# A change to a kernel

A Trainium2 kernel in raw Bass. Each change is traced through the code before it is run; then its result is given, and at the end why.

## The inputs

From the reference program:

~~~python
kernel_name = 'mk_xattn_ffn_d4_seqx_r8_213d5e'
~~~

The reference program's inputs, by name, type and shape:

~~~text
x: float32 [32, 64, 128]
ctx_1024: float32 [32, 64, 128]
mask_SxS2_ff0: float32 [64, 64]
L0_xattn_Lx: float32 [16, 128, 64]
L0_xattn_Ly: float32 [16, 128, 64]
L0_xattn_Lo: float32 [1, 16, 1, 64]
L0_xattn_Tx: float32 [16, 128, 64]
L0_xattn_Ty: float32 [16, 128, 64]
L0_xattn_To0: float32 [1, 16, 1, 64]
L0_xattn_To1: float32 [1, 1, 128]
L0_ffn_Wqkv: float32 [6, 128, 3072]
L0_ffn_q_scale: float32 [6, 64]
L0_ffn_k_scale: float32 [6, 64]
L0_ffn_Wo: float32 [6, 1024, 128]
L0_ffn_ln_g: float32 [6, 128]
L0_ffn_ln_b: float32 [6, 128]
L0_ffn_W1: float32 [6, 128, 682]
L0_ffn_b1: float32 [6, 682]
L0_ffn_W2: float32 [6, 341, 128]
L0_ffn_b2: float32 [6, 128]
L1_xattn_w_q: float32 [128, 128]
L1_xattn_b_q: float32 [128]
L1_xattn_w_k: float32 [128, 128]
L1_xattn_b_k: float32 [128]
L1_xattn_w_v: float32 [128, 128]
L1_xattn_b_v: float32 [128]
L1_xattn_w_out: float32 [128, 128]
L1_xattn_b_out: float32 [128]
L1_ffn_weight: float8_e4m3fn [128, 128]
L1_ffn_weight_scale: float32 []
L1_ffn_bias: float32 [128]
L2_xattn_Wq: float32 [128, 128]
L2_xattn_Wk: float32 [128, 128]
L2_xattn_Wv: float32 [128, 128]
L2_xattn_Wo: float32 [128, 128]
L2_xattn_bo: float32 [128]
L2_ffn_Wfc_s: float32 [128, 512]
L2_ffn_bfc_s: float32 [512]
L2_ffn_Wproj_s: float32 [512, 128]
L2_ffn_bproj_s: float32 [128]
L2_ffn_Wr: float32 [128, 8]
L2_ffn_Wfc: float32 [8, 128, 512]
L2_ffn_bfc: float32 [8, 512]
L2_ffn_Wproj: float32 [8, 512, 128]
L2_ffn_bproj: float32 [8, 128]
L3_xattn_Wq: float32 [128, 128]
L3_xattn_bq: float32 [128]
L3_xattn_Wk: float32 [128, 128]
L3_xattn_bk: float32 [128]
L3_xattn_Wv: float32 [128, 128]
L3_xattn_bv: float32 [128]
L3_xattn_Wo: float32 [128, 128]
L3_xattn_bo: float32 [128]
L3_ffn_Wp: float32 [128, 128]
L3_ffn_sim_matrix: float32 [8, 128]
L3_ffn_temperature: float32 []
L3_ffn_W1: float32 [8, 128, 512]
L3_ffn_b1: float32 [8, 512]
L3_ffn_W2: float32 [8, 512, 128]
L3_ffn_b2: float32 [8, 128]
~~~

## The kernel

This version passes the check below. Parts that the changes do not touch are left out, as marked.

~~~python
from contextlib import ExitStack
import numpy as np
import concourse.bass as bass
from concourse import mybir
F32 = mybir.dt.float32
BF16 = mybir.dt.bfloat16
I32 = mybir.dt.int32
ALU = mybir.AluOpType
ACT = mybir.ActivationFunctionType
AX = mybir.AxisListType
P = 128
SEQ = 64
TILES = 16
HEADS, HD = 16, 64
PAIRS = HEADS // 2
DEPTH = 6
# ... lines 17 to 23 left out
def build(nc, a, out):
    ctx = ExitStack()
    with ctx:
# ... lines 27 to 32 left out
        def sem(name, first=0):
# ... lines 34 to 46 left out
        k.stats = sb("stats", [P, 2, 6])
        k.mv = sb("mv", [P, 2, 2])
        k.rstd = sb("rstd", [P, 2, 1])
        k.normed = sb("normed", [P, 2, P])
# ... lines 51 to 54 left out
        k.logit = sb("logit", [P, 2, HEADS, SEQ])
        k.prob = sb("prob", [P, 2, HEADS, SEQ])
        k.probT = sb("probT", [P, PAIRS, P])
        k.oT = sb("oT", [P, PAIRS, P])
        k.top = sb("top", [P, 2, HEADS])
        k.den = sb("den", [P, 2, HEADS])
        k.rden = sb("rden", [P, 2, HEADS])
        k.w0 = pb("w0", [P, 1024])
        k.w1 = pb("w1", [P, 1024])
        k.w2 = pb("w2", [P, 1024])
        k.pt = pb("pt", [P, 512])
        k.py = pb("py", [P, 512])
# ... lines 67 to 102 left out
        k.s_cols = sb("s_cols", [P, 3, 3])
# ... lines 104 to 107 left out
        k.s_rows = sb("s_rows", [P, P])
        k.s_oT = sb("s_oT", [P, P])
# ... lines 110 to 168 left out
        k.s_psum = sem("s_psum", PHANTOM)
        k.masked = sem("masked", PHANTOM)
        k.top_ready = sem("top_ready", PHANTOM)
        k.shifted = sem("shifted", PHANTOM)
# ... lines 173 to 176 left out
        k.pT_psum = sem("pT_psum", PHANTOM)
        k.pT_ready = sem("pT_ready", PHANTOM)
        k.o_psum = sem("o_psum", PHANTOM)
        k.oT_ready = sem("oT_ready", PHANTOM)
        k.y_psum = sem("y_psum", PHANTOM)
        k.updated = sem("updated", PHANTOM)
        k.ctx_loaded = [sem("ctx_even"), sem("ctx_odd")]
        k.norm = Names()
        k.norm.stat = sem("norm_stat", PHANTOM)
        k.norm.mv = sem("norm_mv", PHANTOM)
        k.norm.eps = sem("norm_eps", PHANTOM)
        k.norm.rstd = sem("norm_rstd", PHANTOM)
        k.norm.normed = sem("norm_normed", PHANTOM)
# ... lines 190 to 239 left out
        k.d.s_psum = sem("small_s_psum", PHANTOM)
        k.d.top = sem("small_top", PHANTOM)
        k.d.shifted = sem("small_shifted", PHANTOM)
        k.d.exp = sem("small_exp", PHANTOM)
        k.d.den = sem("small_den", PHANTOM)
        k.d.rden = sem("small_rden", PHANTOM)
        k.d.pT_psum = sem("small_pT_psum", PHANTOM)
        k.d.pT_ready = sem("small_pT_ready", PHANTOM)
        k.d.o_psum = sem("small_o_psum", PHANTOM)
        k.d.rows = sem("small_rows", PHANTOM)
        k.d.o_turned = sem("small_o_turned", PHANTOM)
        k.d.oT_ready = sem("small_oT_ready", PHANTOM)
        k.d.y_psum = sem("small_y_psum", PHANTOM)
        k.d.updated = sem("small_updated", PHANTOM)
# ... lines 254 to 267 left out
        for n in (2, 3):
# ... lines 269 to 272 left out
            e.logits = sem(f"experts{n}_logits")
            e.below = sem(f"experts{n}_below")
            e.exp = sem(f"experts{n}_exp")
# ... lines 276 to 303 left out
        def _(sp):
            sync_program(nc, sp, k, a, out)
        @block.tensor
        def _(pe):
            tensor_program(nc, pe, k)
        @block.scalar
        def _(act):
            scalar_program(nc, act, k)
        @block.vector
        def _(dve):
            vector_program(nc, dve, k)
        @block.gpsimd
        def _(pool):
# ... lines 317 to 319 left out
def steps(eng, first, step):
    with eng.Fori(1, TILES - 2, 2) as t:
        step(first + t, 1, t)
        step(first + t + 1, 0, t + 1)
    step(first + (TILES - 1), 1, TILES - 1)
def tile(ap, t):
    return ap[:, t, :] if isinstance(t, int) else ap[:, bass.ds(t, 1), :].rearrange("p a n -> p (a n)")
def cross0_tensor(pe, k, first):
    def front(T, s):
        pe.wait_ge(k.norm.normed, T + 1)
        pe.wait_ge(k.xT_ready, T)
        pe.transpose(k.pt[:, 0:P], k.normed[:, s, :], k.ident[:, :]).then_inc(k.xT_psum, 1)
        pe.wait_ge(k.xT_ready, T + 1)
        pe.wait_ge(k.oT_ready, T - 1)
        for h in range(PAIRS):
            mm = pe.matmul(k.w0[:, h * P:(h + 1) * P], k.a_ly[:, h * P:(h + 1) * P], k.xT[:, s, :],
                           start=True, stop=True)
        mm.then_inc(k.q_psum, 1)
        pe.wait_ge(k.ctx_loaded[s], 8 * (T - s - first) + 16)
        pe.wait_ge(k.masked, T)
        for h in range(PAIRS):
            mm = pe.matmul(k.w1[:, h * P:(h + 1) * P], k.a_lx[:, h * P:(h + 1) * P], k.ctxT[:, s, :],
                           start=True, stop=True)
        mm.then_inc(k.k_psum, 1)
        pe.wait_ge(k.pT_ready, T - 1)
        for b in range(2):
            for p in range(2):
                mm = pe.matmul(k.w2[64 * p:64 * p + 64, 512 * b:512 * b + 512],
                               k.ctxT[:, s, 64 * b:64 * b + 64], k.a_tx[:, p, :], start=True, stop=True)
        mm.then_inc(k.v_psum, 1)
    def step(T, s, t):
        front(T, s)
        attend_tail_tensor(pe, k, T - 1, 1 - s, k.a_ty, k.a_to1, k.qT_ready)
        wait_apart(pe, k, k.qT_ready, T + 1)
        pe.wait_ge(k.kT_ready, T + 1)
        scores_tensor(pe, k, s)
# ... lines 356 to 361 left out
def wait_apart(eng, k, s, value):
    if not isinstance(value, int):
        eng.to_reg(value)
    eng.wait_ge(k.consts, 5)
    eng.wait_ge(s, value)
# ... lines 367 to 370 left out
def scores_tensor(pe, k, s):
# ... lines 372 to 378 left out
    mm.then_inc(k.s_psum, 1)
def attend_tail_tensor(pe, k, T, s, w_out, b_out, w0_free, ahead=1):
    pe.wait_ge(k.prob_ready, T + 1)
    pe.wait_ge(k.v_ready, T + 1 + ahead)
    for h in range(PAIRS):
        mm = pe.transpose(k.w2[:, h * P:(h + 1) * P], k.prob[:, s, 2 * h:2 * h + 2, :].rearrange("p a m -> p (a m)"), k.ident[:, :])
    mm.then_inc(k.pT_psum, 1)
    wait_apart(pe, k, k.pT_ready, T + 1)
    pe.wait_ge(w0_free, T + 1 + ahead)
# ... lines 388 to 394 left out
    mm.then_inc(k.o_psum, 1)
    pe.wait_ge(k.oT_ready, T + 1)
    pe.wait_ge(k.updated, T)
# ... lines 398 to 402 left out
    mm.then_inc(k.y_psum, 1)
def cross0_scalar(act, k, first):
    def front(T, s):
        act.wait_ge(k.xT_psum, T + 1)
        act.copy(k.xT[:, s, :], k.pt[:, 0:P]).then_inc(k.xT_ready, 1)
    def fill(T, s):
        act.wait_ge(k.k_psum, T + 1)
        act.copy(k.kT[:, s, :, :], k.w1[:, :]).then_inc(k.kT_ready, 1)
        act.wait_ge(k.v_psum, T + 1)
        act.copy(k.v2[:, s, :, :], k.w2[:, :]).then_inc(k.v_ready, 1)
    def step(T, s, t):
        front(T, s)
        exp_scalar(act, k, T - 1, 1 - s, 0.125)
        fill(T, s)
        probT_scalar(act, k, T - 1)
# ... lines 418 to 422 left out
def exp_scalar(act, k, T, s, scale):
    act.wait_ge(k.shifted, T + 1)
    act.activation(k.prob[:, s, :, :], k.logit[:, s, :, :], ACT.Exp, scale=scale).then_inc(k.exp_ready, 1)
def probT_scalar(act, k, T):
    act.wait_ge(k.pT_psum, T + 1)
    act.wait_ge(k.o_psum, T)
    act.copy(k.probT[:, :, :], k.w2[:, :]).then_inc(k.pT_ready, 1)
def softmax_shift_vector(dve, k, T, s, mask):
    dve.wait_ge(k.s_psum, T + 1)
    flat = k.logit[:, s, :, :]
    dve.tensor_tensor(flat.rearrange("p (h a) m -> p a h m", a=2),
                      k.w1[:, :].rearrange("p (a h m) -> p a h m", a=2, m=SEQ),
                      mask[:, None, None, :].broadcast_to([P, 2, PAIRS, SEQ]), ALU.add).then_inc(k.masked, 1)
    dve.wait_ge(k.masked, T + 1)
    dve.tensor_reduce(k.top[:, s, :], flat, AX.X, ALU.max).then_inc(k.top_ready, 1)
    dve.wait_ge(k.top_ready, T + 1)
    dve.tensor_tensor(flat, flat, k.top[:, s, :, None].broadcast_to([P, HEADS, SEQ]),
                      ALU.subtract).then_inc(k.shifted, 1)
def softmax_sum_vector(dve, k, T, s):
    dve.wait_ge(k.exp_ready, T + 1)
    dve.tensor_reduce(k.den[:, s, :], k.prob[:, s, :, :], AX.X,
                      ALU.add).then_inc(k.den_ready, 1)
    dve.wait_ge(k.den_ready, T + 1)
    dve.reciprocal(k.rden[:, s, :], k.den[:, s, :]).then_inc(k.rden_ready, 1)
def softmax_scale_gpsimd(pool, k, T, s):
    pool.wait_ge(k.rden_ready, T + 1)
    flat = k.prob[:, s, :, :]
    pool.tensor_tensor(flat, flat, k.rden[:, s, :, None].broadcast_to([P, HEADS, SEQ]),
                       ALU.mult).then_inc(k.prob_ready, 1)
def stats_vector(dve, k, n, T, s, rows):
    dve.bn_stats(k.stats[:, s, :], rows).then_inc(n.stat, 1)
    wait_apart(dve, k, n.stat, T + 1)
    dve.bn_aggr(k.mv[:, s, :], k.stats[:, s, :]).then_inc(n.mv, 1)
def normalise_vector(dve, k, n, T, s, rows, to):
    dve.wait_ge(n.rstd, T + 1)
    return dve.tensor_scalar(to, rows, k.mv[:, s, 0:1], k.rstd[:, s, :], ALU.subtract, ALU.mult)
def rstd_gpsimd(pool, k, n, T, s):
    pool.wait_ge(n.mv, T + 1)
    pool.tensor_tensor(k.rstd[:, s, :], k.mv[:, s, 1:2], k.eps[:, 0:1], ALU.add).then_inc(n.eps, 1)
    pool.wait_ge(n.eps, T + 1)
    pool.tensor_tensor(k.rstd[:, s, :], k.rstd[:, s, :], k.power[:, 0:1], ALU.pow).then_inc(n.rstd, 1)
def cross0_vector(dve, k, first):
    def norm(T, s, t):
        rows = tile(k.x, t)
        stats_vector(dve, k, k.norm, T, s, rows)
        dve.wait_ge(k.xT_psum, T - 1)
        normalise_vector(dve, k, k.norm, T, s, rows, k.normed[:, s, :]).then_inc(k.norm.normed, 1)
    def q_bias(T, s):
        dve.wait_ge(k.q_psum, T + 1)
        dve.tensor_tensor(k.qT[:, s, :, :], k.w0[:, :].rearrange("p (h n) -> p h n", n=P),
                          k.a_lo[:, :, None].broadcast_to([P, PAIRS, P]), ALU.add).then_inc(k.qT_ready, 1)
    def tail(T, t):
        dve.wait_ge(k.o_psum, T + 1)
        dve.wait_ge(k.y_psum, T)
        dve.tensor_tensor(k.oT[:, :, :], k.w0[:, :].rearrange("p (h n) -> p h n", n=P),
                          k.a_to0[:, :, None].broadcast_to([P, PAIRS, P]), ALU.add).then_inc(k.oT_ready, 1)
        dve.wait_ge(k.y_psum, T + 1)
        dve.tensor_tensor(tile(k.x, t), tile(k.x, t), k.py[:, 0:P], ALU.add).then_inc(k.updated, 1)
    def step(T, s, t):
        norm(T, s, t)
        softmax_shift_vector(dve, k, T - 1, 1 - s, k.a_mask)
        q_bias(T, s)
        softmax_sum_vector(dve, k, T - 1, 1 - s)
        tail(T - 1, t - 1)
# ... lines 487 to 489 left out
    last = first + TILES - 1
# ... lines 491 to 493 left out
def cross0_gpsimd(pool, k, first):
    def step(T, s, t):
        rstd_gpsimd(pool, k, k.norm, T, s)
        softmax_scale_gpsimd(pool, k, T - 1, 1 - s)
# ... lines 498 to 500 left out
def fresh_vector(dve, k, n):
# ... lines 502 to 508 left out
    for t in range(TILES):
        last = dve.tensor_scalar(k.y[:, t, :], k.x[:, t, :], k.mv4[:, t, 0:1], k.rstd4[:, t:t + 1],
                                 ALU.subtract, ALU.mult)
    last.then_inc(k.all_normed, 1)
def fresh_gpsimd(pool, k, n):
    pool.wait_ge(k.all_mv, n)
    pool.tensor_tensor(k.rstd4[:, :], k.mv4[:, :, 1], k.eps[:, 0:1].broadcast_to([P, TILES]),
                       ALU.add).then_inc(k.all_eps, 1)
# ... lines 517 to 520 left out
def local_steps(eng, first, step):
    def single(i):
        step(first + i, i % 2, i, [0 <= i + n < TILES for n in (2, 1, 0, -1, -2, -3)])
# ... lines 524 to 531 left out
def local_tensor(pe, k, first):
    def step(T, s, t, has):
        _, after, this, before, before2, before3 = has
# ... lines 535 to 544 left out
        if before:
            if before3:
                wait_apart(pe, k, k.oT_ready, T - 2)
# ... lines 548 to 557 left out
        if this:
            if before2:
                pe.wait_ge(k.shifted, T - 1)
# ... lines 561 to 566 left out
        if before3:
            pe.wait_ge(k.oT_ready, T - 2)
            pe.wait_ge(k.updated, T - 3)
# ... lines 570 to 580 left out
        if before2:
# ... lines 582 to 587 left out
            mm.then_inc(k.pT_psum, 1)
        if before:
            if this:
                pe.wait_ge(k.k_turned, T + 1)
            else:
                pe.wait_ge(k.shifted, T - 1)
# ... lines 594 to 598 left out
        if before2:
            wait_apart(pe, k, k.pT_ready, T - 1)
# ... lines 601 to 608 left out
            mm.then_inc(k.o_psum, 1)
        if before3:
            rows(range(PAIRS // 2, PAIRS)).then_inc(k.y_psum, 1)
        if before:
# ... lines 613 to 627 left out
            mm.then_inc(k.s_psum, 1)
    def rows(pairs):
        for h in pairs:
            mm = pe.matmul(k.py[:, 0:P], k.oT[:, h, :], k.b_wo[:, h, :], start=(h == 0), stop=(h == PAIRS - 1))
        return mm
# ... lines 633 to 640 left out
def local_scalar(act, k, first, qfirst):
    def copy_y(T, s, t):
        act.copy(k.ytile[:, s, :], tile(k.y, t)).then_inc(k.y_copied, 1)
    def shift(T, s):
        act.wait_ge(k.xT_psum, T + 1)
        act.copy(k.sT[0:64, s, :], k.pt[0:64, 0:P])
        act.copy(k.sT[64:P, s, :].rearrange("p (b n) -> p b n", b=2)[:, :, 1:SEQ],
                 k.pt[64:P, 0:P].rearrange("p (b n) -> p b n", b=2)[:, :, 0:SEQ - 1]).then_inc(k.half_shifted, 1)
    def step(T, s, t, has):
        after2, after, this, before, before2, _ = has
        if before2:
            for half, (shifted, ready) in enumerate(((k.low_shifted, k.low_exp), (k.shifted, k.exp_ready))):
                heads = slice(8 * half, 8 * half + 8)
                act.wait_ge(shifted, T - 1)
                act.activation(k.prob[:, s, heads, :], k.logit[:, s, heads, :], ACT.Exp, scale=8.0).then_inc(ready, 1)
        if this:
            act.wait_ge(k.q_psum, T + 1)
            act.wait_ge(k.q_norm2, T)
            act.activation(k.sq[:, 0, :, :], k.w0[:, :], ACT.Square).then_inc(k.q_squared, 1)
        if this:
            act.wait_ge(k.k_psum, T + 1)
            act.wait_ge(k.k_norm2, T)
            act.activation(k.sq[:, 1, :, :], k.w1[:, :], ACT.Square).then_inc(k.k_squared, 1)
        if before:
            act.wait_ge(k.v_psum, T)
            act.copy(k.v2[:, 1 - s, :, :], k.w2[:, :]).then_inc(k.v_ready, 1)
        if before:
            act.wait_ge(k.qT_psum, T)
            act.copy(k.qT[:, 1 - s, :, :], k.w0[:, :]).then_inc(k.qT_ready, 1)
        if before2:
            act.wait_ge(k.pT_psum, T - 1)
            act.copy(k.probT[:, :, :], k.w2[:, :]).then_inc(k.pT_ready, 1)
        if before:
            act.wait_ge(k.kT_psum, T)
            act.copy(k.kT[:, 1 - s, :, :], k.w1[:, :]).then_inc(k.kT_ready, 1)
        if after:
            shift(T + 1, 1 - s)
        if after2:
            copy_y(T + 2, s, t + 2)
        if before2:
            act.wait_ge(k.o_psum, T - 1)
            act.wait_ge(k.y_psum, T - 2)
            act.copy(k.oT[:, :, :], k.w2[:, :]).then_inc(k.oT_ready, 1)
# ... lines 684 to 690 left out
def local_vector(dve, k, first):
    def rotate(T, s, i, w, turned, squared, transposed, added):
# ... lines 693 to 699 left out
        for to, of in ((slice(0, half), slice(half, HD)), (slice(half, HD), slice(0, half))):
            last = dve.tensor_tensor(k.turned[:, i, :, to], heads[:, :, of],
                                     k.rot[:, 2 * i + 1, None, to].broadcast_to([P, HEADS, half]), ALU.mult)
        last.then_inc(turned, 1)
    def reciprocal_norms(T, s):
# ... lines 705 to 711 left out
        dve.tensor_scalar(r.bitcast(I32), m.bitcast(I32), -0.5, float(0x5f3759df), ALU.mult,
                          ALU.add).then_inc(k.newton_step, 1)
        for n in range(3):
            dve.wait_ge(k.newton_step, T * NEWTON + (2 + 3 * n))
            dve.tensor_tensor(u, r, r, ALU.mult).then_inc(k.newton_step, 1)
            dve.wait_ge(k.newton_step, T * NEWTON + (3 + 3 * n))
            dve.scalar_tensor_tensor(out=u, in0=u, scalar=-0.5, in1=m, op0=ALU.mult,
                                     op1=ALU.mult).then_inc(k.newton_step, 1)
            dve.wait_ge(k.newton_step, T * NEWTON + (4 + 3 * n))
            dve.scalar_tensor_tensor(out=r, in0=u, scalar=1.5, in1=r, op0=ALU.add,
                                     op1=ALU.mult).then_inc(k.newton_step, 1)
    def step(T, s, t, has):
        _, _, this, _, before2, before3 = has
        if before2:
            scores = k.w1[:, :].rearrange("p (a h m) -> p h a m", a=2, m=SEQ)
            by_pair = (lambda ap: ap.rearrange("p (h a) m -> p h a m", a=2) if len(ap.shape) == 3
                       else ap.rearrange("p (h a) -> p h a", a=2))
            dve.wait_ge(k.s_psum, T - 1)
            dve.tensor_reduce(by_pair(k.top[:, s, :]), scores, AX.X, ALU.max).then_inc(k.top_ready, 1)
            dve.wait_ge(k.top_ready, T - 1)
            for half, shifted in enumerate((k.low_shifted, k.shifted)):
                heads, pairs = slice(8 * half, 8 * half + 8), slice(4 * half, 4 * half + 4)
                dve.tensor_tensor(by_pair(k.logit[:, s, heads, :]), scores[:, pairs, :, :],
                                  by_pair(k.top[:, s, heads])[:, :, :, None].broadcast_to([P, PAIRS // 2, 2, SEQ]),
                                  ALU.subtract).then_inc(shifted, 1)
            for half, ready in enumerate((k.low_exp, k.exp_ready)):
                heads = slice(8 * half, 8 * half + 8)
                dve.wait_ge(ready, T - 1)
                last = dve.tensor_reduce(k.den[:, s, heads], k.prob[:, s, heads, :], AX.X, ALU.add)
            last.then_inc(k.den_ready, 1)
            dve.wait_ge(k.den_ready, T - 1)
            dve.reciprocal(k.rden[:, s, :], k.den[:, s, :]).then_inc(k.rden_ready, 1)
        if this:
            rotate(T, s, 0, k.w0, k.q_turned, k.q_squared, k.qT_psum, k.q_added)
            rotate(T, s, 1, k.w1, k.k_turned, k.k_squared, k.kT_psum, k.k_added)
            for i, norm2 in enumerate((k.q_norm2, k.k_norm2)):
                dve.tensor_reduce(k.norm2[:, i, :], k.sq[:, i, :, :], AX.X, ALU.add).then_inc(norm2, 1)
            reciprocal_norms(T, s)
        if before3:
            dve.wait_ge(k.y_psum, T - 2)
            dve.tensor_tensor(tile(k.y, t - 3), tile(k.y, t - 3), k.py[:, 0:P], ALU.add).then_inc(k.updated, 1)
    dve.wait_ge(k.b_loaded, B_LOADS * (first - PHANTOM))
    dve.tensor_tensor(k.rot[:, :, :].rearrange("p a d -> p (a d)"), k.rope[:, :], k.b_scales[:, :],
                      ALU.mult).then_inc(k.rot_ready, 1)
    dve.wait_ge(k.rot_ready, (first - PHANTOM) // TILES)
    local_steps(dve, first, step)
def local_gpsimd(pool, k, first):
    def norm(T, s, i, added, final):
        pool.wait_ge(added, T + 1)
        pool.tensor_tensor(k.straights[s][:, i, :, :], k.straights[s][:, i, :, :],
                           k.rnorms[:, s, i, :, None].broadcast_to([P, HEADS, HD]), ALU.mult).then_inc(final, 1)
    def add(T, s, i, turned, added):
        pool.wait_ge(turned, T + 1)
        pool.tensor_tensor(k.straights[s][:, i, :, :], k.straights[s][:, i, :, :], k.turned[:, i, :, :],
                           ALU.add).then_inc(added, 1)
    def step(T, s, t, has):
        _, _, this, before, before2, _ = has
        if before:
            pool.wait_ge(k.newton_step, T * NEWTON)
            norm(T - 1, 1 - s, 0, k.q_added, k.q_final)
            norm(T - 1, 1 - s, 1, k.k_added, k.k_final)
        if before2:
            softmax_scale_gpsimd(pool, k, T - 2, s)
        if this:
            add(T, s, 0, k.q_turned, k.q_added)
            add(T, s, 1, k.k_turned, k.k_added)
    local_steps(pool, first, step)
QUADS = TILES // 4
def gated_tensor(pe, k, first, qfirst):
    def front(Q, q, s):
        pe.wait_ge(k.xnT_ready, Q)
        pe.matmul(k.pt[:, 0:256].rearrange("p (j d) -> p j d", j=4), k.shift[:, :], k.y[:, 4 * q:4 * q + 4, 64:P],
                  start=True, stop=True).then_inc(k.sh_psum, 1)
        pe.wait_ge(k.quad_normed, Q + 1)
        pe.wait_ge(k.xs_high, Q + 1)
        for j in range(4):
            mm = pe.transpose(k.pt[:, j * P:(j + 1) * P], k.xs[:, s, j, :], k.ident[:, :])
        mm.then_inc(k.quad_turned, 1)
    def hidden(Q, s):
        pe.wait_ge(k.xnT_ready, Q + 1)
        for c, (at, n) in enumerate(CHUNKS):
            w = (k.w0, k.w1, k.w2)[c]
# ... lines 794 to 797 left out
    def output(Q):
        pe.wait_ge(k.y_done, Q)
        pe.wait_ge(k.hid_ready, 3 * Q + 3)
        for j in range(4):
            for c, (at, n) in enumerate(CHUNKS):
                pe.matmul(k.py[:, j * P:(j + 1) * P], k.hid[0:n, c, j * P:(j + 1) * P], k.c_w2[0:n, c, :],
                          start=(c == 0), stop=False)
            mm = pe.matmul(k.py[:, j * P:(j + 1) * P], k.ones[0:1, :], k.c_b2[0:1, :], start=False, stop=True)
        mm.then_inc(k.out_psum, 1)
    pe.wait_ge(k.c_loaded, C_LOADS * (first - PHANTOM))
    pe.wait_ge(k.updated, first + TILES)
    front(qfirst, 0, 0)
    for q in range(QUADS):
        if q + 1 < QUADS:
            front(qfirst + (q + 1), q + 1, (q + 1) % 2)
        hidden(qfirst + q, q % 2)
        output(qfirst + q)
def gated_scalar(act, k, first, qfirst):
    def front(Q, q, s):
        act.wait_ge(k.quad_turned, Q - 1)
        act.copy(k.xs[:, s, :, 0:64], k.y[:, 4 * q:4 * q + 4, 0:64]).then_inc(k.xs_low, 1)
        act.wait_ge(k.sh_psum, Q + 1)
        act.copy(k.xs[:, s, :, 64:P], k.pt[:, 0:256].rearrange("p (j d) -> p j d", j=4)).then_inc(k.xs_high, 1)
    def gelu(Q):
        for c, (at, n) in enumerate(CHUNKS):
            act.wait_ge(k.hid_psum, 3 * Q + (c + 1))
            act.wait_ge(k.hid_ready, 3 * Q + (c - 2))
            act.activation(k.gate[0:n, c, :], (k.w0, k.w1, k.w2)[c][0:n, 0:512], ACT.Gelu,
                           bias=k.c_cols[0:n, 5 + c:6 + c]).then_inc(k.gated, 1)
    act.wait_ge(k.updated, first + TILES)
    act.wait_ge(k.c_loaded, C_LOADS * (first - PHANTOM))
    front(qfirst, 0, 0)
    for q in range(QUADS):
        if q + 1 < QUADS:
            front(qfirst + (q + 1), q + 1, (q + 1) % 2)
        gelu(qfirst + q)
def gated_vector(dve, k, first, qfirst):
    def front(Q, q, s):
        dve.wait_ge(k.xs_low, Q + 1)
        dve.wait_ge(k.xs_high, Q + 1)
        for j in range(4):
            last = dve.bn_stats(k.stats4[:, 4 * s + j, :], k.xs[:, s, j, :])
        last.then_inc(k.quad_stat, 1)
        wait_apart(dve, k, k.quad_stat, Q + 1)
        for j in range(4):
            last = dve.bn_aggr(k.mv4[:, 4 * s + j, :], k.stats4[:, 4 * s + j, :])
        last.then_inc(k.quad_mv, 1)
        dve.wait_ge(k.quad_rstd, Q + 1)
        for j in range(4):
            last = dve.tensor_scalar(k.xs[:, s, j, :], k.xs[:, s, j, :], k.mv4[:, 4 * s + j, 0:1],
                                     k.rstd4[:, 4 * s + j:4 * s + j + 1], ALU.subtract, ALU.mult)
        last.then_inc(k.quad_normed, 1)
        dve.wait_ge(k.quad_turned, Q + 1)
        dve.tensor_scalar(k.xnT[:, s, :], k.pt[:, :], k.c_cols[:, 0:1], k.c_cols[:, 1:2],
                          ALU.mult, ALU.add).then_inc(k.xnT_ready, 1)
    def hidden(Q):
        for c, (at, n) in enumerate(CHUNKS):
            dve.wait_ge(k.gated, 3 * Q + (c + 1))
            dve.wait_ge(k.out_psum, Q)
            dve.scalar_tensor_tensor(out=k.hid[0:n, c, :], in0=(k.w0, k.w1, k.w2)[c][0:n, 512:1024],
                                     scalar=k.c_cols[0:n, 2 + c:3 + c], in1=k.gate[0:n, c, :],
                                     op0=ALU.add, op1=ALU.mult).then_inc(k.hid_ready, 1)
    def output(Q, q):
        dve.wait_ge(k.out_psum, Q + 1)
        rows = k.y[:, 4 * q:4 * q + 4, :].rearrange("p j n -> p (j n)")
        dve.tensor_tensor(rows, rows, k.py[:, :], ALU.add).then_inc(k.y_done, 1)
    dve.wait_ge(k.c_loaded, C_LOADS * (first - PHANTOM))
    front(qfirst, 0, 0)
    for q in range(QUADS):
        if q + 1 < QUADS:
            front(qfirst + (q + 1), q + 1, (q + 1) % 2)
        hidden(qfirst + q)
        output(qfirst + q, q)
def gated_gpsimd(pool, k, first, qfirst):
    for q in range(QUADS):
        Q, s = qfirst + q, q % 2
        r = k.rstd4[:, 4 * s:4 * s + 4]
        pool.wait_ge(k.quad_mv, Q + 1)
# ... lines 876 to 881 stand in the diff
        pe.wait_ge(k.norm.normed, T + (TILES + 1))
        pe.wait_ge(d.v_ready, T)
        pe.transpose(k.pt[:, 0:P], k.normed[:, s, :], k.ident[:, :]).then_inc(d.xT_psum, 1)
        pe.wait_ge(k.ctx_loaded[s], 8 * (T - s - first) + (16 + 128 * (n + 1)))
        pe.wait_ge(d.oT_ready, T - 1)
        pe.matmul(k.w0[:, 512:512 + P], k.s_w[:, n, 1, :], k.ctxT[:, s, :], start=True, stop=True).then_inc(d.k_psum, 1)
# ... lines 888 to 899 stand in the diff
        for b in range(2):
            for g in range(2):
                r = slice(64 * g, 64 * g + 64)
# ... lines 903 to 922 stand in the diff
        pe.wait_ge(d.oT_ready, T + 1)
# ... lines 924 to 937 stand in the diff
        act.wait_ge(d.xT_psum, T + 1)
# ... lines 939 to 1015 stand in the diff
        rstd_gpsimd(pool, k, k.norm, T + TILES, s)
    step(first, 0, 0)
    steps(pool, first, step)
def quantise_vector(dve, k):
    q = k.quant
    w = k.s_w[:, 2, :, :]
    dve.tensor_reduce(k.wmax[:, :], w, AX.X, ALU.max, apply_absolute_value=True).then_inc(q.wmax, 1)
    dve.wait_ge(q.turned, 1)
    link(dve, k, dve.tensor_reduce(k.wmaxT[:, :], k.pt[0:4, 0:P], AX.X, ALU.max))
    dve.tensor_scalar(k.wdiag[:, :], k.ident[0:4, 0:4], k.wmaxT[:, 0:1], None, ALU.mult).then_inc(q.diag, 1)
    dve.wait_ge(q.spread, 1)
    link(dve, k, dve.tensor_scalar(k.wstep[:, :], k.pt[:, P:P + 4], 1.0 / 127.0, None, ALU.mult))
    link(dve, k, dve.reciprocal(k.wrstep[:, :], k.wstep[:, :]))
    wide = (lambda c: c[:, :, None].broadcast_to([P, 4, P]))
    link(dve, k, dve.tensor_tensor(w, w, wide(k.wrstep), ALU.mult))
    link(dve, k, dve.tensor_scalar(w, w, 12582912.0, 12582912.0, ALU.add, ALU.subtract))
    link(dve, k, dve.tensor_scalar(w, w, -128.0, 127.0, ALU.max, ALU.min))
    dve.tensor_tensor(w, w, wide(k.wstep), ALU.mult).then_inc(q.done, 1)
def quantise_tensor(pe, k):
    pe.wait_ge(k.quant.wmax, 1)
    pe.transpose(k.pt[0:4, 0:P], k.wmax[:, :], k.ident[:, :]).then_inc(k.quant.turned, 1)
    pe.wait_ge(k.quant.diag, 1)
    pe.matmul(k.pt[:, P:P + 4], k.ones4[:, :], k.wdiag[:, :], start=True, stop=True).then_inc(k.quant.spread, 1)
    pe.wait_ge(k.quant.done, 1)
def fp8_weight_vector(dve, k):
    integer = mybir.dt.int32
    link(dve, k, dve.tensor_copy(k.f_int[:, :], k.f_bytes[:, :]))
    link(dve, k, dve.tensor_scalar(k.f_mag[:, :], k.f_int[:, :], 127, None, ALU.bitwise_and))
    link(dve, k, dve.tensor_scalar(k.f_low[:, :], k.f_mag[:, :], 2.0 ** -9, 2.0 ** -6, ALU.mult, ALU.min))
    link(dve, k, dve.tensor_scalar(k.f_val[:, :].bitcast(integer), k.f_mag[:, :], 20, None, ALU.logical_shift_left))
    link(dve, k, dve.scalar_tensor_tensor(out=k.f_val[:, :], in0=k.f_val[:, :], scalar=2.0 ** 120,
                                          in1=k.f_low[:, :], op0=ALU.mult, op1=ALU.max))
    link(dve, k, dve.tensor_scalar(k.f_low[:, :], k.f_int[:, :], 128.0, -2.0, ALU.is_ge, ALU.mult))
    dve.scalar_tensor_tensor(out=k.f_w[:, :], in0=k.f_low[:, :], scalar=1.0, in1=k.f_val[:, :],
                             op0=ALU.add, op1=ALU.mult).then_inc(k.f.weight, 1)
def fp8_vector(dve, k):
    f = k.f
    y, words = k.y[:, :, :], k.logit[:, :, :, :].rearrange("p a h n -> p (a h n)").rearrange("p (t n) -> p t n", n=P)
    wide = (lambda c: c[:, :, None].broadcast_to([P, TILES, P]))
    dve.wait_ge(k.all_normed, 2)
    link(dve, k, dve.tensor_reduce(k.f_scale[:, :], y, AX.X, ALU.max, apply_absolute_value=True))
    link(dve, k, dve.tensor_scalar(k.f_scale[:, :], k.f_scale[:, :], 1e-12, 1.0 / 448.0, ALU.max, ALU.mult))
    link(dve, k, dve.reciprocal(k.f_rscale[:, :], k.f_scale[:, :]))
    link(dve, k, dve.tensor_tensor(y, y, wide(k.f_rscale), ALU.mult))
    link(dve, k, dve.tensor_scalar(words.bitcast(mybir.dt.int32), y.bitcast(mybir.dt.int32), 0x7F800000, None,
                                   ALU.bitwise_and))
    link(dve, k, dve.tensor_scalar(words, words, 2.0 ** -6, 1.5 * 2.0 ** 20, ALU.max, ALU.mult))
    link(dve, k, dve.tensor_tensor(y, y, words, ALU.add))
    dve.tensor_tensor(k.f_q[:, :, :], y, words, ALU.subtract).then_inc(f.quantised, 1)
    link(dve, k, dve.tensor_tensor(k.x[:, :, :], k.x[:, :, :], k.f_bias[:, None, :].broadcast_to([P, TILES, P]),
                                   ALU.add))
    link(dve, k, dve.tensor_scalar(k.f_scale[:, :], k.f_scale[:, :], k.f_ws[:, 0:1], None, ALU.mult))
    for t in range(TILES):
        w = k.w1 if t < 8 else k.w2
        if t % 8 == 0:
            dve.wait_ge(f.product, t // 8 + 1)
        last = dve.scalar_tensor_tensor(out=k.x[:, t, :], in0=w[:, (t % 8) * P:(t % 8 + 1) * P],
                                        scalar=k.f_scale[:, t:t + 1], in1=k.x[:, t, :], op0=ALU.mult, op1=ALU.add)
    last.then_inc(f.done, 1)
    dve.wait_ge(f.done, 1)
def fp8_tensor(pe, k):
    f, turned = k.f, k.w0[:, :].bitcast(BF16)
    pe.wait_ge(f.quantised, 1)
    pe.wait_ge(f.weight, 1)
    for t in range(TILES):
        mm = pe.transpose(turned[:, t * P:(t + 1) * P], k.f_q[:, t, :], k.ident16[:, :])
        if t % 8 == 7:
            mm.then_inc(f.turned, 1)
    for t in range(TILES):
        if t % 8 == 0:
            pe.wait_ge(f.qT, t // 8 + 1)
        w = k.w1 if t < 8 else k.w2
        mm = pe.matmul(w[:, (t % 8) * P:(t % 8 + 1) * P], k.f_qT[:, t, :], k.f_w[:, :], start=True, stop=True)
        if t % 8 == 7:
            mm.then_inc(f.product, 1)
def fp8_scalar(act, k):
    f, turned = k.f, k.w0[:, :].bitcast(BF16)
    for c in range(2):
        act.wait_ge(f.turned, c + 1)
        act.copy(k.f_qT[:, 8 * c:8 * c + 8, :], turned[:, 1024 * c:1024 * c + 1024]).then_inc(f.qT, 1)
def experts_prelude_tensor(pe, k, e, similar):
    for q in range(QUADS):
# ... lines 1098 to 1105 left out
        if similar:
            w = (k.w0, k.w1)[q // 2]
            pe.matmul(w[:, 512 * (q % 2):512 * (q % 2) + 512], k.m_wp[:, :], k.m_xT[:, q, :],
                      start=True, stop=True).then_inc(e.raw, 1)
        else:
            for j in range(4):
                t = 4 * q + j
                mm = pe.matmul(k.py[:, 8 * t:8 * t + 8], k.m_xT[:, q, j * P:(j + 1) * P], k.m_wr[:, :],
                               start=True, stop=True)
    if similar:
# ... lines 1116 to 1118 left out
        for t in range(TILES):
# ... lines 1120 to 1122 left out
            pe.matmul(k.py[:, 8 * t:8 * t + 8], k.m_projT[:, t * P:(t + 1) * P], k.m_wr[:, :], start=True, stop=True)
            mm = pe.matmul(k.py[:, P + t:P + t + 1], k.m_sq[:, t * P:(t + 1) * P], k.onescol[:, :],
                           start=True, stop=True)
    mm.then_inc(e.logits, 1)
def experts_tensor(pe, k, e, ne):
    bank = (lambda i: k.w2[:, 512 * (i % 2):512 * (i % 2) + 512])
    def quad(q):
        G = (lambda i: q * ne + (e.first + i))
        def hidden(i):
            for c in range(4):
                w = (k.w0, k.w1)[c // 2]
# ... lines 1134 to 1171 left out
def experts_scalar(act, k, e, ne, similar, gelu):
    for q in range(QUADS):
        act.wait_ge(e.turned, q + 1)
        act.copy(k.m_xT[:, q, :], k.pt[:, :]).then_inc(e.xnT, 1)
        if similar:
            w = (k.w0, k.w1)[q // 2][:, 512 * (q % 2):512 * (q % 2) + 512]
            act.wait_ge(e.raw, q + 1)
            act.copy(k.m_projT[:, 512 * q:512 * q + 512], w).then_inc(e.projT, 1)
            act.activation(k.m_sq[:, 512 * q:512 * q + 512], w, ACT.Square).then_inc(e.squares, 1)
    if similar:
        act.wait_ge(e.sim_turned, 1)
        act.copy(k.m_wr[:, :], k.pt[:, 0:8]).then_inc(e.sim_T, 1)
    act.wait_ge(e.below, 1)
    act.activation(k.m_exp[:, :, :], k.m_exp[:, :, :], ACT.Exp).then_inc(e.exp, 1)
    with act.Fori(0, QUADS) as q:
        for i in range(ne):
            G = q * ne + (e.first + i)
            for c in range(4):
# ... lines 1190 to 1193 left out
                act.activation(k.m_hid[i % 2][:, c, :], w[:, 512 * (c % 2):512 * (c % 2) + 512], gelu,
                               bias=k.m_bfc[:, i, c:c + 1]).then_inc(e.hid_ready, 1)
    for c in range(2):
        act.wait_ge(e.gate_turned, c + 1)
        act.copy(k.m_gateT[0:ne, 1024 * c:1024 * c + 1024], (k.w0, k.w1)[c][0:ne, :]).then_inc(e.gateT, 1)
def similar_vector(dve, k, e):
    dve.wait_ge(e.loaded, 16 * EXPERT3_LOADS)
    link(dve, k, dve.tensor_tensor(k.m_simsq[:, :], k.m_sim[:, :], k.m_sim[:, :], ALU.mult))
    dve.reciprocal(k.m_rtemp[:, :], k.m_temp[:, :]).then_inc(e.cooled, 1)
    dve.tensor_reduce(k.m_simn[:, :], k.m_simsq[:, :], AX.X, ALU.add).then_inc(e.sim_norm2, 1)
    dve.wait_ge(e.sim_rnorm, 1)
    dve.tensor_scalar(k.m_sim[:, :], k.m_sim[:, :], k.m_simn[:, 0:1], None, ALU.mult).then_inc(e.sim_scaled, 1)
def gates_vector(dve, k, e, similar):
    lg, wide = k.m_logit[:, :, :], [P, TILES, 8]
    dve.wait_ge(e.logits, 1)
    raw = k.py[:, 0:P].rearrange("p (t e) -> p t e", e=8)
    if similar:
        dve.tensor_copy(k.m_norm2[:, :], k.py[:, P:P + TILES]).then_inc(e.norm2, 1)
# ... lines 1212 to 1218 left out
    dve.tensor_tensor(k.m_exp[:, :, :], lg, k.m_top[:, :, None].broadcast_to(wide), ALU.subtract).then_inc(e.below, 1)
# ... lines 1220 to 1229 left out
    dve.wait_ge(e.exp, 1)
# ... lines 1231 to 1234 left out
    dve.tensor_tensor(k.m_gate[:, :, 0:8], k.m_exp[:, :, :], k.m_top[:, :, None].broadcast_to(wide),
                      ALU.mult).then_inc(e.gates, 1)
    dve.wait_ge(e.gates, 1)
def experts_vector(dve, k, e, ne, similar):
# ... lines 1239 to 1241 left out
    with dve.Fori(0, QUADS) as q:
        for i in range(ne):
# ... lines 1244 to 1247 left out
            dve.tensor_tensor(k.m_scaled[:, i % 2, :, :], bank,
                              k.m_gate[:, bass.ds(q * 4, 4), i:i + 1].broadcast_to([P, 4, P]),
                              ALU.mult).then_inc(e.scaled, 1)
    dve.wait_ge(e.added, e.first + ne * QUADS)
    for c in range(2):
        dve.wait_ge(e.bias_psum, c + 1)
        rows = k.x[:, 8 * c:8 * c + 8, :].rearrange("p t n -> p (t n)")
        dve.tensor_tensor(rows, rows, (k.w2, k.w0)[c][:, :], ALU.add).then_inc(e.done, 1)
    dve.wait_ge(e.done, 2)
def experts_gpsimd(pool, k, e, ne, similar):
# ... lines 1258 to 1266 left out
    with pool.Fori(0, QUADS) as q:
        for i in range(ne):
            G = q * ne + (e.first + i)
            rows = k.x[:, bass.ds(q * 4, 4), :]
            wait_apart(pool, k, e.scaled, G + 1)
            pool.wait_ge(e.added, G)
            pool.tensor_tensor(rows, rows, k.m_scaled[:, i % 2, :, :], ALU.add).then_inc(e.added, 1)
# ... lines 1274 to 1301 left out
def small_ctx(sp, k, a, n):
    first, ctx = PHANTOM + TILES * n, a["ctxT"]
    before = (k.v_psum, PHANTOM + TILES) if n == 0 else (k.d.v_psum, first)
    for s in range(2):
        sp.wait_ge(*before)
# ... lines 1307 to 1323 left out
def sync_program(nc, sp, k, a, out):
    first = PHANTOM
# ... lines 1326 to 1337 left out
    sp.wait_ge(k.updated, PHANTOM + TILES)
    load_experts(sp, k, a, 2, k.e[0], 9)
    with sp.Fori(1, DEPTH) as d:
        sp.wait_ge(k.updated, d * TILES + (PHANTOM + TILES))
# ... lines 1342 to 1352 left out
def tensor_program(nc, pe, k):
# ... lines 1354 to 1367 left out
    pe.wait_ge(k.d.updated, PHANTOM + 2 * TILES)
# ... lines 1369 to 1375 left out
    pe.wait_ge(k.d.updated, PHANTOM + 3 * TILES)
# ... lines 1377 to 1392 left out
def vector_program(nc, dve, k):
# ... lines 1394 to 1402 left out
    dve.wait_ge(k.updated, PHANTOM + TILES)
# ... lines 1404 to 1409 left out
    dve.tensor_tensor(k.x[:, :, :], k.x[:, :, :], k.y[:, :, :], ALU.add).then_inc(k.x_done, 1)
    dve.wait_ge(k.x_done, 1)
    small_vector(dve, k, 0)
    dve.wait_ge(k.d.updated, PHANTOM + TILES)
# ... lines 1414 to 1417 left out
    dve.wait_ge(k.d.updated, PHANTOM + 2 * TILES)
# ... lines 1419 to 1422 left out
    dve.wait_ge(k.d.updated, PHANTOM + 3 * TILES)
# ... lines 1424 to 1465 left out
def layout(i):
# ... lines 1467 to 1485 left out
    w2 = np.zeros((DEPTH, 3 * P, P), np.float32)
# ... lines 1487 to 1532 left out
~~~

## The check

Each version is built for the chip and then run in the instruction-level simulator with its race detector on. The run must end, and the outputs must be finite and agree with the reference within bounds. A version can fail by a data race, a semaphore race, a deadlock, NaN or inf, wrong values, a read of memory that it has not written, or a refusal by the build. The simulator fills memory that was never written with NaN and refuses most reads of bytes that still belong to an earlier tile.

## Change 1, to the kernel above

~~~diff
--- before.py
+++ after.py
@@ -876,6 +876,15 @@
         pool.tensor_tensor(r, k.mv4[:, 4 * s:4 * s + 4, 1], k.eps[:, 0:4], ALU.add).then_inc(k.quad_eps, 1)
         pool.wait_ge(k.quad_eps, Q + 1)
         pool.tensor_tensor(r, r, k.power[:, 0:4], ALU.pow).then_inc(k.quad_rstd, 1)
+def small_steps(eng, first, step):
+    def single(i):
+        step(first + i, i % 2, i, [0 <= i + n < TILES for n in (2, 1, 0, -1)])
+    single(0)
+    with eng.Fori(1, TILES - 4, 2) as t:
+        step(first + t, 1, t, [True] * 4)
+        step(first + t + 1, 0, t + 1, [True] * 4)
+    for i in range(TILES - 3, TILES + 1):
+        single(i)
 def small_tensor(pe, k, n):
     d, first = k.d, PHANTOM + TILES * n
     def front(T, s):
@@ -888,12 +897,15 @@
         pe.wait_ge(d.xT_ready, T + 1)
         pe.wait_ge(d.rows, T - 1)
         pe.matmul(k.w0[:, 0:P], k.s_w[:, n, 0, :], k.xT[:, s, :], start=True, stop=True).then_inc(d.q_psum, 1)
+    def values(T, s):
         for p in range(2):
             for b in range(2):
                 mm = pe.matmul(k.pt[64 * p:64 * p + 64, 64 * b:64 * b + 64], k.ctxT[:, s, 64 * b:64 * b + 64],
                                k.s_w[:, n, 2, 64 * p:64 * p + 64], start=True, stop=True)
         mm.then_inc(d.v_psum, 1)
     def scores(T, s):
+        if not isinstance(T, int):
+            pe.to_reg(T)
         wait_apart(pe, k, d.q_ready, T + 1)
         pe.wait_ge(d.k8_ready, T + 1)
         pe.wait_ge(d.shifted, T)
@@ -903,20 +915,24 @@
                 mm = pe.matmul(k.w1[64 * b:64 * b + 64, 512 * g:512 * g + 512], k.s_qT[r, s, 64 * b:64 * b + 64],
                                k.s_k8[r, s, :, 64 * b:64 * b + 64], start=True, stop=True)
         mm.then_inc(d.s_psum, 1)
-    def tail(T, s, ahead=1):
+    def turn(T, s):
         pe.wait_ge(d.exp, T + 1)
         pe.wait_ge(d.pT_ready, T)
         for h in range(PAIRS):
             mm = pe.transpose(k.w2[:, h * P:(h + 1) * P],
                               k.prob[:, s, 2 * h:2 * h + 2, :].rearrange("p a m -> p (a m)"), k.ident[:, :])
         mm.then_inc(d.pT_psum, 1)
+    def attend(T, s, ahead):
+        if not isinstance(T, int):
+            pe.to_reg(T + 1 + ahead)
         wait_apart(pe, k, d.pT_ready, T + 1)
         pe.wait_ge(d.q_ready, T + 1 + ahead)
-        for b in range(2):
-            for h in range(PAIRS):
+        for h in range(PAIRS):
+            for b in range(2):
                 mm = pe.matmul(k.w0[64 * b:64 * b + 64, 16 * h:16 * h + 16], k.probT[:, h, 64 * b:64 * b + 64],
                                k.s_v[:, s, b, h, :, :].rearrange("p a d -> p (a d)"), start=True, stop=True)
         mm.then_inc(d.o_psum, 1)
+    def rows(T, ahead):
         pe.wait_ge(d.rows, T + 1)
         pe.wait_ge(d.k8_ready, T + 1 + ahead)
         pe.transpose(k.w0[:, 512:512 + P], k.s_rows[:, :], k.ident[:, :]).then_inc(d.o_turned, 1)
@@ -924,14 +940,23 @@
         pe.wait_ge(d.updated, T)
         pe.matmul(k.py[:, 0:P], k.s_oT[:, :], k.s_w[:, n, 3, :], start=True, stop=False)
         pe.matmul(k.py[:, 0:P], k.ones[0:1, :], k.s_bo[0:1, n, :], start=False, stop=True).then_inc(d.y_psum, 1)
-    def step(T, s, t):
-        front(T, s)
-        tail(T - 1, 1 - s)
-        scores(T, s)
+    def step(T, s, t, has):
+        _, after, this, before = has
+        if this:
+            scores(T, s)
+        if before:
+            turn(T - 1, 1 - s)
+        if after:
+            front(T + 1, 1 - s)
+        if before:
+            attend(T - 1, 1 - s, 2 if after else 1 if this else 0)
+        if after:
+            values(T + 1, 1 - s)
+        if before:
+            rows(T - 1, 2 if after else 1 if this else 0)
     front(first, 0)
-    scores(first, 0)
-    steps(pe, first, step)
-    tail(first + TILES - 1, 1, ahead=0)
+    values(first, 0)
+    small_steps(pe, first, step)
 def small_scalar(act, k, n, scale):
     d, first = k.d, PHANTOM + TILES * n
     def front(T, s):
@@ -939,77 +964,79 @@
         act.copy(k.xT[:, s, :], k.pt[:, 0:P]).then_inc(d.xT_ready, 1)
         act.wait_ge(d.q_psum, T + 1)
         act.activation(k.s_qT[:, s, :], k.w0[:, 0:P], ACT.Identity, bias=k.s_cols[:, n, 0:1]).then_inc(d.q_ready, 1)
+    def values(T, s):
         act.wait_ge(d.v_psum, T + 1)
         for p in range(2):
             last = act.copy(k.s_v[64 * p:64 * p + 64, s, :, :, p, :],
                             k.pt[64 * p:64 * p + 64, 0:P].rearrange("p (b h d) -> p b h d", b=2, d=8))
         last.then_inc(d.v_ready, 1)
-    def exp(T, s):
-        act.wait_ge(d.shifted, T + 1)
-        act.activation(k.prob[:, s, :, :], k.logit[:, s, :, :], ACT.Exp, scale=scale).then_inc(d.exp, 1)
-    def tail(T):
-        act.wait_ge(d.pT_psum, T + 1)
-        act.wait_ge(d.o_psum, T)
-        act.copy(k.probT[:, :, :], k.w2[:, :]).then_inc(d.pT_ready, 1)
-        act.wait_ge(d.o_turned, T + 1)
-        act.wait_ge(d.y_psum, T)
-        act.activation(k.s_oT[:, :], k.w0[:, 512:512 + P], ACT.Identity,
-                       bias=k.s_cols[:, n, 2:3]).then_inc(d.oT_ready, 1)
-    def step(T, s, t):
-        exp(T - 1, 1 - s)
-        front(T, s)
-        tail(T - 1)
+    def step(T, s, t, has):
+        _, after, this, before = has
+        if before:
+            act.wait_ge(d.pT_psum, T)
+            act.wait_ge(d.o_psum, T - 1)
+            act.copy(k.probT[:, :, :], k.w2[:, :]).then_inc(d.pT_ready, 1)
+        if after:
+            front(T + 1, 1 - s)
+        if this:
+            act.wait_ge(d.shifted, T + 1)
+            act.activation(k.prob[:, s, :, :], k.logit[:, s, :, :], ACT.Exp, scale=scale).then_inc(d.exp, 1)
+        if after:
+            values(T + 1, 1 - s)
+        if before:
+            act.wait_ge(d.o_turned, T)
+            act.wait_ge(d.y_psum, T - 1)
+            act.activation(k.s_oT[:, :], k.w0[:, 512:512 + P], ACT.Identity,
+                           bias=k.s_cols[:, n, 2:3]).then_inc(d.oT_ready, 1)
     front(first, 0)
-    steps(act, first, step)
-    last = first + TILES - 1
-    exp(last, 1)
-    tail(last)
+    values(first, 0)
+    small_steps(act, first, step)
 def small_vector(dve, k, n):
     d, first = k.d, PHANTOM + TILES * n
-    def norm(T, s, t):
-        rows = tile(k.x, t)
-        stats_vector(dve, k, k.norm, T + TILES, s, rows)
+    def stats(T, s, t):
+        stats_vector(dve, k, k.norm, T + TILES, s, tile(k.x, t))
+    def normalise(T, s, t):
         dve.wait_ge(d.xT_psum, T - 1)
-        normalise_vector(dve, k, k.norm, T + TILES, s, rows, k.normed[:, s, :]).then_inc(k.norm.normed, 1)
+        normalise_vector(dve, k, k.norm, T + TILES, s, tile(k.x, t), k.normed[:, s, :]).then_inc(k.norm.normed, 1)
     def keys(T, s):
         dve.wait_ge(d.k_psum, T + 1)
         dve.scalar_tensor_tensor(out=k.s_k8[:, s, :, :], in0=k.w0[:, None, 512:512 + P].broadcast_to([P, 8, P]),
                                  scalar=k.s_cols[:, n, 1:2], in1=k.member[:, :, None].broadcast_to([P, 8, P]),
                                  op0=ALU.add, op1=ALU.mult).then_inc(d.k8_ready, 1)
-    def softmax(T, s):
-        logits = k.w1[:, :].rearrange("p (h m) -> p h m", m=SEQ)
-        dve.wait_ge(d.s_psum, T + 1)
-        dve.tensor_reduce(k.top[:, s, :], logits, AX.X, ALU.max).then_inc(d.top, 1)
-        dve.wait_ge(d.top, T + 1)
-        dve.tensor_tensor(k.logit[:, s, :, :], logits, k.top[:, s, :, None].broadcast_to([P, HEADS, SEQ]),
-                          ALU.subtract).then_inc(d.shifted, 1)
-    def total(T, s):
-        dve.wait_ge(d.exp, T + 1)
-        dve.tensor_reduce(k.den[:, s, :], k.prob[:, s, :, :], AX.X, ALU.add).then_inc(d.den, 1)
-        dve.wait_ge(d.den, T + 1)
-        dve.reciprocal(k.rden[:, s, :], k.den[:, s, :]).then_inc(d.rden, 1)
-    def tail(T, s, t):
-        dve.wait_ge(d.o_psum, T + 1)
-        dve.wait_ge(d.rden, T + 1)
-        dve.wait_ge(d.o_turned, T)
-        dve.tensor_tensor(k.s_rows[:, :].rearrange("p (h d) -> p h d", d=8),
-                          k.w0[:, 0:P].rearrange("p (h d) -> p h d", d=8),
-                          k.rden[:, s, :, None].broadcast_to([P, HEADS, 8]), ALU.mult).then_inc(d.rows, 1)
-        dve.wait_ge(d.y_psum, T + 1)
-        dve.tensor_tensor(tile(k.x, t), tile(k.x, t), k.py[:, 0:P], ALU.add).then_inc(d.updated, 1)
-    def step(T, s, t):
-        softmax(T - 1, 1 - s)
-        norm(T, s, t)
-        keys(T, s)
-        total(T - 1, 1 - s)
-        tail(T - 1, 1 - s, t - 1)
-    norm(first, 0, 0)
+    def step(T, s, t, has):
+        after2, after, this, before = has
+        if this:
+            logits = k.w1[:, :].rearrange("p (h m) -> p h m", m=SEQ)
+            dve.wait_ge(d.s_psum, T + 1)
+            dve.tensor_reduce(k.top[:, s, :], logits, AX.X, ALU.max).then_inc(d.top, 1)
+            dve.wait_ge(d.top, T + 1)
+            dve.tensor_tensor(k.logit[:, s, :, :], logits, k.top[:, s, :, None].broadcast_to([P, HEADS, SEQ]),
+                              ALU.subtract).then_inc(d.shifted, 1)
+        if after2:
+            stats(T + 2, s, t + 2)
+        if after:
+            keys(T + 1, 1 - s)
+        if before:
+            dve.wait_ge(d.exp, T)
+            dve.tensor_reduce(k.den[:, 1 - s, :], k.prob[:, 1 - s, :, :], AX.X, ALU.add).then_inc(d.den, 1)
+            dve.wait_ge(d.den, T)
+            dve.reciprocal(k.rden[:, 1 - s, :], k.den[:, 1 - s, :]).then_inc(d.rden, 1)
+            dve.wait_ge(d.o_psum, T)
+            dve.wait_ge(d.rden, T)
+            dve.wait_ge(d.o_turned, T - 1)
+            dve.tensor_tensor(k.s_rows[:, :].rearrange("p (h d) -> p h d", d=8),
+                              k.w0[:, 0:P].rearrange("p (h d) -> p h d", d=8),
+                              k.rden[:, 1 - s, :, None].broadcast_to([P, HEADS, 8]), ALU.mult).then_inc(d.rows, 1)
+        if after2:
+            normalise(T + 2, s, t + 2)
+        if before:
+            dve.wait_ge(d.y_psum, T)
+            dve.tensor_tensor(tile(k.x, t - 1), tile(k.x, t - 1), k.py[:, 0:P], ALU.add).then_inc(d.updated, 1)
+    for i in range(2):
+        stats(first + i, i, i)
+        normalise(first + i, i, i)
     keys(first, 0)
-    steps(dve, first, step)
-    last = first + TILES - 1
-    softmax(last, 1)
-    total(last, 1)
-    tail(last, 1, TILES - 1)
+    small_steps(dve, first, step)
 def small_gpsimd(pool, k, n):
     first = PHANTOM + TILES * n
     def step(T, s, t):
~~~

### Trace

1. Hunks in order.
 - H1 adds `small_steps`: `single(0)`, `Fori(1, TILES - 4, 2)`, singles 13 to 16, with flags `[after2, after, this, before]`.
 - H2 splits the V matmuls (bank `pt`, sem `v_psum`) out of PE `front` into `values`, and adds `pe.to_reg(T)` in `scores`.
 - H3 splits PE `tail` into `turn` (`w2`, `pT_psum`), `attend` (`w0[:, 0:128]`, `o_psum`) and `rows` (`w0[:, 512:640]`, `py`), and swaps the b/h loop order.
 - H4 is the new PE `step`: scores(T), turn(T-1), front(T+1), attend(T-1), values(T+1), rows(T-1).
 - H5 reorders ACT: probT(T-1), front(T+1), exp(T), values(T+1), oT(T-1).
 - H5 also reorders DVE: softmax(T), stats(T+2), keys(T+1), total and rows(T-1), normalise(T+2), update(T-1). The prologue normalises two tiles.
 - GpSimd keeps `step(first, 0, 0)` and `steps`.

2. Loop cover. The Fori gives t = 1, 3, 5, 7, 9, 11, so it runs steps 1 to 12. Singles 13 to 16 follow. Flags: i=0 is T,T,T,F; 13 is all true; 14 is F,T,T,T; 15 is F,F,T,T; 16 is F,F,F,T. Slot is i%2 and t starts odd, so `step(first + t, 1, ...)` agrees. Every tile gets each stage once. This closes.

3. Counting convention, needed for every wait. The semaphores are made with `PHANTOM`, and `first = PHANTOM + TILES * n`. `scores` for tile T waits `d.q_ready, T + 1`, and the program waits `k.d.updated, PHANTOM + TILES` after stage 0. So value T+1 means tile T is done, and at the start of a stage each counter stands at `first`. Write F for `first`.

4. Prologue. DVE runs stats(F), normalise(F), stats(F+1), normalise(F+1). The latter waits `d.xT_psum, T - 1` = F, already met. GpSimd handles `rstd` for F, then begins step F+1, whose `rstd_gpsimd` needs only `n.mv` for F+1. PE front(F): `v_ready` >= F and `oT_ready` >= F-1 are met; K, Q, then values(F). ACT front(F) copies xT and q, then `values`. DVE keys(F) follows `k_psum` >= F+1. No stall.

5. Is `normed` overwritten too early? normalise(T+2) waits `xT_psum` >= T+1, so the transpose of tile T, which shares the slot, is done. `mv` and `rstd` of that slot were last read by normalise(T), before the `n.stat` increment that stats(T+2) waits for ahead of writing `mv`, and before the `n.mv` increment that lets GpSimd write `rstd` again. Closed.

6. Step F (i=0). PE scores(F): `q_ready` and `k8_ready` >= F+1, `shifted` >= F; all met. front(F+1): `v_ready` >= F+1, so `pt` is free; `oT_ready` >= (F+1)-1 = F, met initially; K into `w0[:, 512:640]`, whose former reader keys(F) was waited for by scores(F). `rows` >= F, met initially; Q into `w0[:, 0:128]`, whose former reader was covered by `q_ready`. values(F+1) follows `xT_ready` >= F+2. ACT does front(F+1), exp(F), values(F+1). DVE does softmax(F), stats(F+2), keys(F+1), normalise(F+2). Nothing blocks.

7. Step F+1, the first with `before`. PE scores(F+1) needs `q_ready` and `k8_ready` >= F+2, both given in step F. turn(F) needs `exp` >= F+1, given. Then front(F+2). Its unchanged lines are `pe.wait_ge(d.oT_ready, T - 1)` and `pe.wait_ge(d.rows, T - 1)`, now called with T = F+2. Both demand F+1, that is, tile F's `s_oT` copied and its rows written. Who increments these?

8. `rows` to F+1: DVE in step F+1, after `dve.wait_ge(d.o_psum, T)` = F+1. That increment comes from PE attend(F), issued in PE step F+1 after front(F+2). `oT_ready` to F+1: ACT in step F+1, after `act.wait_ge(d.o_turned, T)` = F+1. That increment comes from PE rows(F), also after front(F+2). PE's front(F+2) therefore waits for results of later PE instructions. A waiting instruction holds the PE stream; the Trainium skill's PSUM page says that only LDWEIGHTS is pulled ahead on TensorE and that matmuls start in program order, so attend(F) cannot overtake.

9. Could some other source supply the counts? In the former code front(T) also needed tile T-2, but tail(T-2) had run one step earlier on PE, so the same constant was met. Now front(T+1) precedes attend(T-1) and rows(T-1), one stage earlier, while its waits are unaltered in the diff. The printed `d.rows` and `d.oT_ready` increments are only those named. An initial value one higher would contradict step 3's end counts.

10. The rest of the cycle agrees: DVE in step F+1 also stops at keys(F+2), needing `k_psum` >= F+3 from the same front(F+2). ACT stops in front(F+2) at `xT_psum` or `q_psum`, before its oT(F). GpSimd and Sync supply neither missing count.

11. Remaining places. attend's `q_ready` with ahead 2, 1 or 0 fits Q(T+1) being copied before O(T-1) overwrites the columns. The b/h swap writes the same disjoint 16-column regions, each a complete start/stop matmul. `to_reg` precedes the Fori waits only. No earlier race shows in steps 4 to 6.

12. Forecast: the cycle in steps 7 and 8 is certain on every schedule and is met at the second step of the first small stage, before any output is stored. The run should stop in a deadlock, with PE at `d.oT_ready` >= F+1.

Verdict before the run: it deadlocks (chance of passing: 3 in 100).

### Result

The version deadlocked.

~~~text
DeadlockException: Deadlock detected!
simulate(): machine quiescent with 15 timeline(s) still parked — deadlock:
  Core 0: PE waits for ACT, ACT waits for PE.
  The program has branches, so an instruction said to be still to come may never run.
  Core 0: PE is stuck at I-2117 (Matmult, kernel.py:896): small_oT_ready (Sem193) is 2 and must be >= 3. ACT I-4549 (Activation, kernel.py:989) would add 1, but comes 6 instructions after I-4539, where ACT is stuck; 17 more instructions would add to it.
  Core 0: ACT is stuck at I-4539 (Activation, kernel.py:966): small_q_psum (Sem176) is 4 and must be >= 5. PE I-2122 (Matmult, kernel.py:899) would a
~~~

## Trying a fix

Steps 7 and 8 found it. PE is held before its K matmul by `small_oT_ready` 2, needing 3, from ACT's copy after the later `rows(F)`; ACT awaits `small_q_psum` 5 from `front(F+2)`. Both `T - 1` waits must become `T - 2`, since only tile `T - 3` precedes.

~~~diff
--- before.py
+++ after.py
@@ -893,8 +893,8 @@
         pe.transpose(k.pt[:, 0:P], k.normed[:, s, :], k.ident[:, :]).then_inc(d.xT_psum, 1)
         pe.wait_ge(k.ctx_loaded[s], 8 * (T - s - first) + (16 + 128 * (n + 1)))
-        pe.wait_ge(d.oT_ready, T - 1)
+        pe.wait_ge(d.oT_ready, T - 2)
         pe.matmul(k.w0[:, 512:512 + P], k.s_w[:, n, 1, :], k.ctxT[:, s, :], start=True, stop=True).then_inc(d.k_psum, 1)
         pe.wait_ge(d.xT_ready, T + 1)
-        pe.wait_ge(d.rows, T - 1)
+        pe.wait_ge(d.rows, T - 2)
         pe.matmul(k.w0[:, 0:P], k.s_w[:, n, 0, :], k.xT[:, s, :], start=True, stop=True).then_inc(d.q_psum, 1)
     def values(T, s):
~~~

In step T, `front(T + 1)` then asks only for tile T-2's `s_oT` copy and rows, both already awaited by `rows(T - 2)` on PE, so the cycle opens and both halves of `w0` stay guarded. Q is still copied before `attend` writes. The prologue may wait for 0, which is harmless. Left over are left-out loads of `ctxT` and any fault that the early stop hid. Chance of passing: 88 in 100.

The patched version passed the check.

The run confirms that lowering both waits by one removes the deadlock and that no second fault hid behind it; the patched version was not run on a chip. It does not test either wait alone. The patch cures the fault and gives up no overlap. "must become `T - 2`" is too strong: `rows` already waits on the PE for the same counts one step earlier, so both waits could also be dropped.

## Why change 1 failed

The deciding rule is from the code and the Trainium skill's PSUM page: matmuls start in program order, so a PE wait cannot be met by what only a later PE instruction leads to. Before the change `tail(T - 2)` ran on the PE before `front(T)`, so `T - 1` was always reachable.

A chip would hang too, since the skill's debugging page lists unsatisfiable semaphore waits as a hang cause (not run).

The trace in hindsight. Steps 7 and 8 decided it, and they hold. Step 3 inferred the starting values because the body of `sem` is left out; the printed value 2 fits them and removes the doubt raised in step 9. Step 10's choice of `xT_psum` or `q_psum` for ACT is settled as `q_psum`. Its claim that DVE stops at `keys(F + 2)` lies outside the part of the message that is printed.

To carry over. When a software pipeline issues a stage one step earlier on an in-order queue, recount each wait inside that stage: its value must be reachable without any later instruction of that queue, and that wait, or an earlier one on the same queue, must still cover another engine's last use of the bytes that the stage overwrites.
